# A change to a kernel

A Trainium2 kernel in raw Bass. Each change is traced through the code before it is run; then its result is given, and at the end why.

## The inputs

The reference program's inputs, by name, type and shape:

~~~text
L0_attn_x: float32 [2, 1024, 128]
L0_attn_ln1_w: float32 [128]
L0_attn_ln2_w: float32 [128]
L0_attn_time_decay: float32 [128]
L0_attn_time_first: float32 [128]
L0_attn_time_mix_k: float32 [128]
L0_attn_time_mix_v: float32 [128]
L0_attn_time_mix_r: float32 [128]
L0_attn_W_key: float32 [128, 128]
L0_attn_W_value: float32 [128, 128]
L0_attn_W_recept: float32 [128, 128]
L0_attn_W_out: float32 [128, 128]
L0_attn_time_mix_k2: float32 [128]
L0_attn_time_mix_r2: float32 [128]
L0_attn_W_key2: float32 [128, 512]
L0_attn_W_value2: float32 [512, 128]
L0_attn_W_recept2: float32 [128, 128]
L0_ffn_wg: float32 [128, 8]
L0_ffn_w1: float32 [8, 128, 512]
L0_ffn_b1: float32 [8, 512]
L0_ffn_w2: float32 [8, 512, 128]
L0_ffn_b2: float32 [8, 128]
L1_attn_qk_w: float32 [128, 128]
L1_attn_qk_b: float32 [128]
L1_attn_v_w: float32 [128, 128]
L1_attn_v_b: float32 [128]
L1_attn_hash_a: float32 [10]
L1_ffn_Wg: float32 [8, 128, 512]
L1_ffn_Wu: float32 [8, 128, 512]
L1_ffn_Wd: float32 [8, 512, 128]
~~~

## The kernel

This version passes the check below. Parts that the changes do not touch are left out, as marked.

~~~python
import math
from contextlib import ExitStack
import concourse.bass as bass
from concourse import mybir
ALU = mybir.AluOpType
ACT = mybir.ActivationFunctionType
AX = mybir.AxisListType
F32 = mybir.dt.float32
F16 = mybir.dt.float16
F32R = mybir.dt.float32r
P = 128
B, T, C = 2, 1024, 128
N = B * T
NT = N // P
CH = 512
NC = N // CH
TPC = CH // P
CPB = T // CH
E = 8
H = 512
HC = H // P
TOPK = 2
CAP = TOPK * N // E
HEADS = 16
DH = C // HEADS
HPG = 4
HG = HEADS // HPG
NG = B * HG
GT = T // P
AUG = P // HPG
HASH = DH + 2
U_HASH = 0.75
MASK = 10000.0
SAFE_SCORE = 60.0
RMS_EPS = 1e-6
LN_EPS = 1e-5
WKV_EPS = 1e-8
CLIP = 20.0
W_SCALE = 256.0
LN1, LN2, DECAY, FIRST, MIXK, MIXV, MIXR, MIXK2, MIXR2, B1 = range(10)
NCOLS = B1 + E * HC
class Shared:
    pass
def schedule(chunks, order):
    return [(s - p, p) for s in range(chunks + len(order) - 1) for p in order if 0 <= s - p < chunks]
def chain(eng, sem, count=None):
    count = [0] if count is None else count
    def link(ins):
        count[0] += 1
        ins.then_inc(sem, 1)
        eng.wait_ge(sem, count[0])
    return link
def shifted(buf, c):
    b, o = c // CPB, 1 + (c % CPB) * CH
    return buf[:, b, o:o + CH], buf[:, b, o - 1:o - 1 + CH]
def scale_raw(nc, pool, g, e):
    if e < E:
        pool.wait_ge(g.raw0_in[e // 2], 64)
        nc.gpsimd.tensor_scalar(g.raw0[:, e, :], g.raw0[:, e, :], W_SCALE, 1.0, ALU.mult, ALU.mult).then_inc(g.raw0_scaled, 1)
    if e >= 1:
        pool.wait_ge(g.w0h_ready, e)
        nc.gpsimd.tensor_tensor(g.w0l[:, e - 1, :], g.raw0[:, e - 1, :], g.w0h[:, e - 1, :], ALU.subtract)
def high_part(nc, act, g, e):
    act.wait_ge(g.raw0_scaled, e + 1)
    nc.scalar.activation(g.w0h[:, e, :], g.raw0[:, e, :], ACT.Copy).then_inc(g.w0h_ready, 1)
def time_mix(nc, g, a):
    with ExitStack() as ctx:
        def sb(name, shape, dt=F32):
            return ctx.enter_context(nc.sbuf_tensor(name, shape, dt))
        def sem(name):
            return ctx.enter_context(nc.semaphore(name))
# ... lines 72 to 90 left out
        pb = g.pb
        tr_bank = lambda c: pb[:, c % 2, :]
        k_ps, v_ps, r_ps = pb[:, 2, :], pb[:, 3, :], pb[:, 4, :]
        out_bank = lambda c: pb[:, 5 + c % 2, :]
        x_in = [sem(f"x_in{c}") for c in range(NC)]
        rows_in = sem("rows_in")
# ... lines 97 to 122 left out
            def load_x(c):
                sp.dma_start(g.x0[:, c * TPC:(c + 1) * TPC, :], a.x_tiles[:, c * TPC:(c + 1) * TPC, :]).then_inc(x_in[c], 16)
# ... lines 125 to 193 left out
        def _(dve):
# ... lines 195 to 198 left out
            for c, phase in plan:
                h, sh = shifted(hT, c)
                if phase == 0:
# ... lines 202 to 204 left out
                    if c == 0:
# ... lines 206 to 208 left out
                        link(nc.vector.tensor_scalar(ew[:, 3:4], ew[:, 0:1], -1.0, -CLIP, ALU.mult, ALU.max))
                        nc.vector.tensor_scalar(ew[:, 1:2], ew[:, 3:4], CLIP, None, ALU.min).then_inc(wclip_ready, 1)
                if phase == 2:
                    dve.wait_ge(hT_ready, c + 1)
# ... lines 213 to 286 left out
def channel_mix(nc, g, a):
    with ExitStack() as ctx:
        def sb(name, shape, dt=F32):
            return ctx.enter_context(nc.sbuf_tensor(name, shape, dt))
        def sem(name):
            return ctx.enter_context(nc.semaphore(name))
# ... lines 293 to 311 left out
        pb = g.pb
        tr_bank = lambda c: pb[:, c % 2, :]
        key_bank = lambda n: pb[:, 2 + n % 2, :]
        r_ps = pb[:, 4, :]
        val_bank = lambda c: pb[:, 5 + c % 2, :]
        w_in = sem("cm_w_in")
        ss_ready = sem("cm_ss_ready")
# ... lines 319 to 340 left out
        def _(sp):
            sp.dma_start(w_k[:, :], a.W_key2).then_inc(w_in, 16)
            sp.dma_start(w_v[:, :, :], a.W_value2.rearrange("(k p) c -> p k c", p=P)).then_inc(w_in, 16)
            sp.dma_start(w_r[:, :], a.W_recept2).then_inc(w_in, 16)
        @block.gpsimd
        def _(pool):
            for c, phase in plan:
                if phase == 0:
                    t = slice(c * TPC, (c + 1) * TPC)
                    pool.wait_ge(ms_ready, c + 1)
                    nc.gpsimd.tensor_tensor(rstd[:, t], ms[:, t], g.minus_half[:, 0:TPC], ALU.pow).then_inc(rstd_ready, 1)
                    scale_raw(nc, pool, g, NC + c)
                if phase == 4:
                    pool.wait_ge(vare_ready, c + 1)
                    nc.gpsimd.tensor_tensor(rs[:, c % 2, :], vare[:, c % 2, :], g.minus_half[:, 0:TPC], ALU.pow).then_inc(rs_ready, 1)
            scale_raw(nc, pool, g, E)
# ... lines 357 to 382 left out
        def _(dve):
# ... lines 384 to 386 left out
            for c, phase in plan:
# ... lines 388 to 392 left out
                if phase == 1:
# ... lines 394 to 396 left out
                    for i in range(TPC):
                        t = c * TPC + i
                        last = nc.vector.tensor_scalar(hx[:, c % 2, i, :], g.x1[:, t, :], rstd[:, t:t + 1], None, ALU.mult)
                    last.then_inc(hx_ready, 1)
                if phase == 2:
# ... lines 402 to 417 left out
                if phase == 4:
# ... lines 419 to 433 left out
                    if c >= 2:
                        dve.wait_ge(rs_ready, c - 1)
                    nc.vector.tensor_scalar(vare[:, c % 2, :], mv[:, c % 2, :, 1], LN_EPS, None, ALU.add).then_inc(vare_ready, 1)
                if phase == 5:
                    dve.wait_ge(rs_ready, c + 1)
# ... lines 439 to 478 left out
def route(nc, g, a):
    with ExitStack() as ctx:
        def sb(name, shape, dt=F32):
            return ctx.enter_context(nc.sbuf_tensor(name, shape, dt))
        def sem(name):
            return ctx.enter_context(nc.semaphore(name))
# ... lines 485 to 504 left out
        pb = g.pb
        tr_bank = lambda c: pb[:, c % 2, :]
        logit_ps = pb[:, 2, 0:NT * E].rearrange("p (t e) -> p t e", e=E)
        within_ps = pb[:, 3, 0:E * TOPK * NT]
        total_ps = pb[:, 3, 256:256 + E * TOPK * NT]
        bias_bank = lambda c: pb[:, 4 + c % 2, :]
        w_in = sem("ro_w_in")
        turned = sem("ro_turned")
# ... lines 513 to 529 left out
        def _(sp):
            sp.dma_start(w_g[:, :], a.wg).then_inc(w_in, 16)
            sp.dma_start(b2[:, :], a.b2).then_inc(w_in, 16)
        @block.gpsimd
        def _(pool):
            nc.gpsimd.memset(upper[:, :], 1.0).then_inc(consts_ready, 1)
            nc.gpsimd.memset(ones[:, :], 1.0).then_inc(consts_ready, 1)
            nc.gpsimd.memset(resets[:, :, :], 1.0).then_inc(consts_ready, 1)
            nc.gpsimd.iota(rank[:, :, :], pattern=[[0, NT], [-1, E]], base=E, channel_multiplier=0,
                           allow_small_or_imprecise_dtypes=True).then_inc(consts_ready, 1)
            pool.wait_ge(consts_ready, 4)
            nc.gpsimd.affine_select(out=upper[:, :], in_=upper[:, :], compare_op=ALU.is_ge, fill=0.0,
                                    base=0, pattern=[[1, P]], channel_multiplier=-1).then_inc(consts_ready, 1)
            nc.gpsimd.memset(resets[:, :, 0:1], 0.0).then_inc(consts_ready, 1)
        @block.scalar
        def _(act):
            for c in range(NC):
                cols = slice(c * CH, (c + 1) * CH)
                act.wait_ge(turned, c + 1)
                nc.scalar.activation(xT[:, cols], tr_bank(c), ACT.Copy).then_inc(xT_ready, 1)
                nc.scalar.activation(g.xh[:, cols], tr_bank(c), ACT.Copy).then_inc(xh_ready, 1)
            act.wait_ge(gap_ready, 1)
            nc.scalar.activation(egap[:, :], gap[:, :], ACT.Exp).then_inc(egap_ready, 1)
            for c in range(NC):
                act.wait_ge(gate_turned, c + 1)
                nc.scalar.activation(gT[:, c * CH:(c + 1) * CH], tr_bank(c)[0:E, :], ACT.Copy).then_inc(gT_ready, 1)
        @block.vector
        def _(dve):
# ... lines 558 to 577 left out
            dve.wait_ge(counts_ready, 1)
            flat = lambda buf: buf[:, :, :, :].rearrange("p e k t -> p (e k t)")
            link(nc.vector.tensor_tensor_scan(flat(upto), resets[:, :, :].rearrange("p e n -> p (e n)"), total_ps, 0.0,
                                              ALU.mult, ALU.add))
# ... lines 582 to 585 left out
            dve.wait_ge(egap_ready, 1)
            link(nc.vector.tensor_scalar(esum[:, :], egap[:, :], 1.0, None, ALU.add))
            link(nc.vector.reciprocal(wk[:, 0, :], esum[:, :]))
            link(nc.vector.tensor_tensor(wk[:, 1, :], egap[:, :], wk[:, 0, :], ALU.mult))
# ... lines 590 to 594 left out
            dve.wait_ge(gate_ready, 1)
            link(nc.vector.tensor_scalar(g.gate_down[:, :, :], g.gate[:, :, :], 1.0 / W_SCALE, None, ALU.mult))
            for c in range(NC):
                cols = slice(c * CH, (c + 1) * CH)
# ... lines 599 to 640 left out
def experts(nc, g, a):
    with ExitStack() as ctx:
        def sb(name, shape, dt=F32):
            return ctx.enter_context(nc.sbuf_tensor(name, shape, dt))
        def sem(name):
            return ctx.enter_context(nc.semaphore(name))
        RING = 4
# ... lines 648 to 651 left out
        pb = g.pb
        hid_bank = lambda n: pb[:, n % RING, :]
        out_bank = lambda c: pb[:, 4 + c % 2, :]
        hid_ready = sem("ex_hid_ready")
        b1_ready = sem("ex_b1_ready")
# ... lines 657 to 661 left out
        def chunks(step, e, final):
            for c in range(NC):
                if c < NC - 1:
                    step(0, e, c + 1)
                elif not final:
                    step(0, e + 1, 0)
                step(1, e, c)
        def every_expert(eng, step):
            step(0, 0, 0)
            with eng.Fori(0, E - 1) as e:
                chunks(step, e, False)
            chunks(step, E - 1, True)
        @block.tensor
        def _(pe):
            def step(layer, e, c):
                q = e * NC + c
                if layer == 0:
                    x = slice(c * CH, (c + 1) * CH)
                    for k in range(HC):
                        pe.wait_ge(hh_ready, q * HC + k + 1)
                        w = slice(k * P, (k + 1) * P)
                        for i, (lhs, rhs) in enumerate(((g.w0h, g.xh), (g.w0h, g.xl), (g.w0l, g.xh))):
                            last = nc.tensor.matmul(hid_bank(k), lhs[:, bass.ds(e, 1), w], rhs[:, x], start=(i == 0), stop=(i == 2))
                        last.then_inc(hid_ready, 1)
                else:
                    pe.wait_ge(hl_ready, q * HC + (RING + HC))
                    pe.wait_ge(out_used, q + 1)
                    for i in range(TPC):
                        tok = slice(i * P, (i + 1) * P)
                        for k in range(HC):
                            w2 = slice(H + k * P, H + (k + 1) * P)
                            for j, (lhs, rhs) in enumerate(((hh, g.w0h), (hh, g.w0l), (hl, g.w0h))):
                                last = nc.tensor.matmul(out_bank(c)[:, tok], lhs[:, c % 2, k, tok], rhs[:, bass.ds(e, 1), w2],
                                                        start=(k == 0 and j == 0), stop=(k == HC - 1 and j == 2))
                    last.then_inc(out_ready, 1)
            pe.sem_inc(out_ready, 2)
# ... lines 698 to 700 left out
            def step(layer, e, c):
                if layer == 0:
                    q = e * NC + c
                    act.wait_ge(b1_ready, e + 1)
                    act.wait_ge(out_ready, q + 1)
                    for k in range(HC):
                        n = q * HC + k
                        b1 = b1_now[:, k:k + 1]
                        act.wait_ge(hid_ready, n + 1)
                        act.wait_ge(hl_ready, n + 1)
                        nc.scalar.activation(h32[:, k, :], hid_bank(k), ACT.Relu, scale=1.0 / W_SCALE, bias=b1)
                        nc.scalar.activation(hh[:, c % 2, k, :], hid_bank(k), ACT.Relu, scale=1.0 / W_SCALE,
                                             bias=b1).then_inc(hh_ready, 1)
# ... lines 714 to 716 left out
        def _(dve):
            def step(layer, e, c):
                q = e * NC + c
                if layer == 0:
                    if c == 0:
                        dve.wait_ge(hh_ready, q * HC + RING)
                        nc.vector.tensor_scalar(b1_now[:, :], g.cols[:, bass.ds(e * HC + B1, HC)], 1.0, None, ALU.mult).then_inc(b1_ready, 1)
                    for k in range(HC):
                        dve.wait_ge(hh_ready, q * HC + (k + 1 + RING))
                        nc.vector.tensor_tensor(hl[:, c % 2, k, :], h32[:, k, :], hh[:, c % 2, k, :], ALU.subtract).then_inc(hl_ready, 1)
                else:
                    dve.wait_ge(out_ready, q + 3)
                    for i in range(TPC):
                        t = c * TPC + i
                        last = nc.vector.scalar_tensor_tensor(
                            out=g.moe[:, t, :], in0=out_bank(c)[:, i * C:(i + 1) * C], scalar=g.gate_down_flat[:, bass.ds(e * NT + t, 1)],
                            in1=g.moe[:, t, :], op0=ALU.mult, op1=ALU.add)
                    last.then_inc(out_used, 1)
# ... lines 735 to 737 left out
def project(nc, g, a, m, ctx):
    stage = Shared()
    def sb(name, shape, dt=F32):
        return ctx.enter_context(nc.sbuf_tensor(name, shape, dt))
    def sem(name):
        return ctx.enter_context(nc.semaphore(name))
    NB = 2 * C + HASH
# ... lines 745 to 770 left out
    pb = g.pb
    tr_bank = lambda c: pb[:, c % 2, :]
    qkv_ps = lambda c: pb[:, 2 + 2 * (c % 2):4 + 2 * (c % 2), :].rearrange("p a n -> p (a n)").rearrange("p (t m) -> p t m", m=2 * C)
    w_in = sem("pj_w_in")
    brow_in = sem("pj_brow_in")
# ... lines 776 to 797 left out
    def of_chunk(buf, c):
        b, t0 = c // CPB, (c % CPB) * TPC
        part = buf[:, b * HG:(b + 1) * HG, t0:t0 + TPC]
        return part.rearrange("p g t h d -> p g (t h) d") if len(buf.shape) == 5 else part.rearrange("p g t h -> p g (t h)")
    def sync(sp):
        sp.dma_start(w_raw[:, 0, :], a.qk_w).then_inc(w_in, 16)
        sp.dma_start(w_raw[:, 1, :], a.v_w).then_inc(w_in, 16)
        for lo, v in ((0, a.qk_b), (C, a.v_b), (2 * C, a.hash_a)):
            sp.dma_start(brow[:, lo:lo + v.shape[0]], v.rearrange("(a n) -> a n", a=1)).then_inc(brow_in, 16)
    def gpsimd(pool):
# ... lines 808 to 811 left out
        for c, phase in late_plan:
# ... lines 813 to 815 left out
            if phase == 3:
                pool.wait_ge(qkv_used, c + 1)
                weights = bcast[:, 2 * C:2 * C + DH].rearrange("p (g n d) -> p g n d", g=1, n=1)
                nc.gpsimd.tensor_tensor(of_chunk(hashed, c), of_chunk(g.q, c), weights.broadcast_to([P, HG, TPC * HPG, DH]),
                                        ALU.mult).then_inc(hashed_ready, 1)
        heads = lambda buf: buf.rearrange("p g h -> p (g h)")
        clear_sides(nc, pool, m)
        pool.wait_ge(mx_ready, 1)
# ... lines 824 to 827 left out
    def scalar(act):
        for c, phase in late_plan:
            if phase == 2:
                act.wait_ge(turned, c + 1)
                if c >= 2:
                    act.wait_ge(qkv_ready, c - 1)
                nc.scalar.activation(xT[:, c % 2, :], tr_bank(c), ACT.Copy).then_inc(xT_ready, 1)
            if phase == 3:
                act.wait_ge(qkv_used, c + 1)
                nc.scalar.activation(of_chunk(squares, c), of_chunk(g.q, c), ACT.Square).then_inc(squares_ready, 1)
    def vector(dve):
        link = chain(dve, dve_step)
        for c, phase in plan:
            rows = slice(c * TPC, (c + 1) * TPC)
            if phase == 0:
# ... lines 843 to 847 left out
                link(last)
                nc.vector.tensor_scalar(vare[:, c % 2, :], mv[:, c % 2, :, 1], LN_EPS, None, ALU.add).then_inc(vare_ready, 1)
            if phase == 1:
                dve.wait_ge(rs_ready, c + 1)
# ... lines 852 to 863 left out
            if phase == 3:
# ... lines 865 to 872 left out
                last.then_inc(qkv_used, 1)
        every = lambda buf: buf[:, :, :, :].rearrange("p g t h -> p (g t h)")
        rowsof = lambda buf: buf[:, :, :, :, :].rearrange("p g t h d -> p (g t h) d")
        per_head = lambda buf: buf.rearrange("p g (o h) -> p g o h", o=1).broadcast_to([P, NG, GT, HPG])
        dve.wait_ge(squares_ready, NC)
        link(nc.vector.tensor_reduce(every(nsq), rowsof(squares), AX.X, ALU.add))
# ... lines 879 to 881 left out
        dve.wait_ge(mxall_ready, 1)
        link(nc.vector.tensor_scalar(sc[:, 0, :, :], mxall[:, :, :], 1e-24, None, ALU.max))
        link(nc.vector.reciprocal(sc[:, 2, :, :], sc[:, 0, :, :]))
        nc.vector.tensor_scalar(sc[:, 1, :, :], sc[:, 2, :, :], U_HASH ** 2, None, ALU.mult).then_inc(s2_ready, 1)
        link(nc.vector.tensor_reduce(longest[:, :], mxall[:, :, :].rearrange("p g h -> p (g h)"), AX.X, ALU.max))
        nc.vector.tensor_scalar(g.large[:, :], longest[:, :], SAFE_SCORE * DH ** 0.5, None, ALU.is_gt).then_inc(m.large_ready, 1)
        link(nc.vector.tensor_scalar(every(hq), every(qa), 0.0, None, ALU.is_ge))
        link(nc.vector.tensor_scalar(every(g.qbit), every(hq), 2.0, -1.0, ALU.mult, ALU.add))
        dve.wait_ge(s2_ready, 1)
        link(nc.vector.tensor_tensor(nsq2[:, :, :, :], nsq[:, :, :, :], per_head(sc[:, 1, :, :]), ALU.mult))
        link(nc.vector.tensor_tensor(every(tmp), every(nsq2), every(nsq2), ALU.mult))
        for i, part in enumerate((nsq2, tmp)):
            link(nc.vector.tensor_scalar(every(part), every(part), -1.0, 0.5, ALU.mult, ALU.add))
            link(nc.vector.tensor_scalar(every(part), every(part), bcast[:, 2 * C + DH + i:2 * C + DH + i + 1], None, ALU.mult))
        link(nc.vector.tensor_tensor(every(tmp), every(tmp), every(nsq2), ALU.add))
        dve.wait_ge(s_ready, 1)
        link(nc.vector.tensor_tensor(pk[:, :, :, :], qa[:, :, :, :], per_head(sc[:, 0, :, :]), ALU.mult))
        link(nc.vector.tensor_tensor(every(pk), every(pk), every(tmp), ALU.add))
        nc.vector.tensor_scalar(every(hk), every(pk), 0.0, None, ALU.is_ge).then_inc(hk_ready, 1)
        dve.wait_ge(hk_ready, 1)
        link(nc.vector.tensor_scalar(every(g.kbit), every(hk), MASK, -MASK / 2, ALU.mult, ALU.add))
# ... lines 903 to 941 left out
def one_group(buf, G):
    if len(buf.shape) == 5:
        return buf[:, bass.ds(G, 1), :, :, :].rearrange("p o t h d -> p (o t h) d")
    return buf[:, bass.ds(G, 1), :, :].rearrange("p o t (h d) -> p (o t h) d", d=1)
def side_rows(buf, lo, n):
    return buf[:, :, :, lo:lo + n].rearrange("p t h d -> p (t h) d")
def clear_sides(nc, pool, m):
    nc.gpsimd.memset(m.qs[:, :, :, :], 0.0).then_inc(m.cleared, 1)
    nc.gpsimd.memset(m.ks[:, :, :, :], 0.0).then_inc(m.cleared, 1)
    nc.gpsimd.memset(m.va[:, :, :, :, :], 0.0).then_inc(m.cleared, 1)
    pool.wait_ge(m.cleared, 3)
    nc.gpsimd.memset(m.qs[:, :, :, 0:1], 1.0).then_inc(m.cleared, 1)
    nc.gpsimd.memset(m.ks[:, :, :, 0:1], -MASK / 2).then_inc(m.cleared, 1)
    nc.gpsimd.memset(m.ks[:, :, :, 2:4], 1.0).then_inc(m.cleared, 1)
    nc.gpsimd.memset(m.va[:, :, :, :, DH:DH + 1], 1.0).then_inc(m.cleared, 1)
def write_sides(nc, dve, g, G, qs, ks, scaled, step, ready, with_lift):
    flat = scaled[:, :, :, :].rearrange("p t h d -> p (t h) d")
    nc.vector.tensor_copy(side_rows(ks, 1, 1), one_group(g.kbit, G))
    nc.vector.tensor_copy(side_rows(qs, 1, 1), one_group(g.qbit, G))
    nc.vector.tensor_scalar(flat, one_group(g.q, G), DH ** -0.5, None, ALU.mult)
    if with_lift:
        nc.vector.tensor_copy(side_rows(qs, 2, 1).bitcast(F32R), one_group(g.lift, G))
# ... lines 964 to 973 left out
def maxima(nc, g, a, m, ctx):
    stage = Shared()
    def sb(name, shape, dt=F32):
        return ctx.enter_context(nc.sbuf_tensor(name, shape, dt))
    def sem(name):
        return ctx.enter_context(nc.semaphore(name))
# ... lines 980 to 982 left out
    pb = g.pb
    place = lambda i: pb[:, 2 * i:2 * i + 2, :].rearrange("p a n -> p (a n)")
    USES = GT * HPG
    step = sem("mx_step")
# ... lines 987 to 992 left out
    def vector(dve):
        dve.wait_ge(m.cleared, 7)
        dve.wait_ge(m.large_ready, 1)
        large = dve.value_load(g.large[0:1, 0:1])
        with dve.If(large > 0):
            with dve.Fori(0, NG) as G:
                write_sides(nc, dve, g, G, qs, ks, scaled, step, sides_ready, False)
                dve.wait_ge(turned, 2 * G + 2)
                nc.vector.tensor_copy(qT, place(2))
                nc.vector.tensor_copy(kT, place(3)).then_inc(taken, 1)
                for t in range(GT):
                    for h in range(HPG):
                        n = t * HPG + h
                        dve.wait_ge(s_ready, G * USES + (n + 1))
                        nc.vector.tensor_reduce(peak[:, t, h:h + 1], place(n % 2), AX.X, ALU.max).then_inc(peak_ready, 1)
                dve.wait_ge(peak_ready, G * USES + USES)
                nc.vector.tensor_scalar(one_group(g.lift, G), peak[:, :, :].rearrange("p t (h d) -> p (t h) d", d=1),
                                        -1.0, None, ALU.mult).then_inc(lift_ready, 1)
                dve.wait_ge(lift_ready, G + 1)
    def tensor(pe):
        pe.wait_ge(m.large_ready, 1)
        large = pe.value_load(g.large[0:1, 0:1])
        with pe.If(large > 0):
            with pe.Fori(0, NG) as G:
                pe.wait_ge(sides_ready, G + 1)
                for i, side in enumerate((qs, ks)):
# ... lines 1019 to 1023 left out
                for t in range(GT):
                    for h in range(HPG):
                        n = t * HPG + h
                        if n >= 2:
                            pe.wait_ge(peak_ready, G * USES + (n - 1))
                        part = slice(h * AUG, (h + 1) * AUG)
                        for half in range(2):
                            cols = slice(half * CH, (half + 1) * CH)
                            last = nc.tensor.matmul(place(n % 2)[:, cols], qT[part, t * P:(t + 1) * P], kT[part, cols],
                                                    start=True, stop=True)
                        last.then_inc(s_ready, 1)
# ... lines 1035 to 1037 left out
def attend(nc, g, a, m, ctx, following):
    stage = Shared()
    def sb(name, shape, dt=F32):
        return ctx.enter_context(nc.sbuf_tensor(name, shape, dt))
    def sem(name):
        return ctx.enter_context(nc.semaphore(name))
# ... lines 1044 to 1047 left out
    pb = g.pb
    ring = lambda pos: pb[:, 2 * (pos % 3):2 * (pos % 3) + 2, :].rearrange("p a n -> p (a n)")
    pv_ps = pb[:, 6:8, :].rearrange("p a n -> p (a n)")
    prep_ready = sem("at_prep_ready")
# ... lines 1052 to 1071 left out
    POS = {kind: pos for pos, (kind, n) in enumerate(uses) if kind != "S"}
    LEN = 36
    def place_free(eng, G, pos, first, last):
        back = pos - 3
        if back < 0:
# ... lines 1077 to 1079 left out
            G = G - 1
# ... lines 1081 to 1083 left out
        if kind == "S":
            eng.wait_ge(exp_done, G * (GT * HPG) + (n + 1))
        if kind == "O" and not first:
            eng.wait_ge(o_ready, G)
        if kind == "Q" and not last:
            eng.wait_ge(qT_ready, G + 2)
        if kind == "Q" and last:
            eng.wait_ge(following.xh_ready, 1)
        if kind == "K" and not last:
            eng.wait_ge(kT_ready, G + 2)
    def take_out(dve, G, turned_ps):
        out = turned_ps.rearrange("p (t h r) -> p t h r", t=GT, h=HPG)
        dve.wait_ge(o_turned, G + 1)
        nc.vector.reciprocal(rden[:, :, :].rearrange("p t (h o) -> p t h o", o=1), out[:, :, :, DH:DH + 1]).then_inc(rden_ready, 1)
        dve.wait_ge(rden_ready, G + 1)
        rows = lambda buf: buf.rearrange("p t h d -> p (t h) d")
        nc.vector.tensor_tensor(
            g.ctx[:, bass.ds(G, 1), :, :, :].rearrange("p o t h d -> p (o t h) d"),
            rows(out[:, :, :, 0:DH]),
            rden[:, :, :].rearrange("p t (h o) -> p (t h) o", o=1).broadcast_to([P, GT * HPG, DH]), ALU.mult).then_inc(o_ready, 1)
    def turn_out(pe, G, to):
        pe.wait_ge(oT_ready, G + 1)
        for t in range(GT):
            last = nc.tensor.transpose(to[:, t * P:(t + 1) * P], oT[:, t * P:(t + 1) * P], g.ident[:, :])
        last.then_inc(o_turned, 1)
    def groups(eng, group):
        group(0, 0, True, False)
        with eng.Fori(0, (NG - 2) // 2) as i:
            group(2 * i + 1, 1, False, False)
            group(2 * i + 2, 0, False, False)
        group(NG - 1, 1, False, True)
    def sync(sp):
        for e in range(E):
            if e >= 2:
                sp.wait_ge(raw1_used, e - 1)
            for i, src in enumerate((a.Wg[e], a.Wu[e])):
                sp.dma_start(raw1[:, e % 2, i * H:(i + 1) * H], src).then_inc(raw1_in[e % 2], 16)
            sp.dma_start(raw1[:, e % 2, 2 * H:3 * H].rearrange("p (k c) -> p k c", k=HC),
                         a.Wd[e].rearrange("(k p) c -> p k c", p=P)).then_inc(raw1_in[e % 2], 16)
    def scalar(act):
        def group(G, par, first, last):
            for pos, (kind, n) in enumerate(uses):
                if kind == "S":
                    kt = n // HPG
                    act.wait_ge(s_ready, G * (GT * HPG) + (n + 1))
                    if n % HPG == 0 and not (first and kt < 2):
                        act.wait_ge(pv_done, G * GT + (kt - 1))
                    nc.scalar.activation(ex[:, kt % 2, n % HPG, :], ring(pos), ACT.Exp).then_inc(exp_done, 1)
                if kind == "Q" and last:
                    following.take_x(act, 0, ring(pos)[:, 0:CH])
        groups(act, group)
    def vector(dve):
        def prepare(G, par, first):
            if not first:
                dve.wait_ge(k_turned, G)
            nc.vector.tensor_copy(va[:, par, :, :, 0:DH].rearrange("p t h d -> p (t h) d"), one_group(g.v, G))
            write_sides(nc, dve, g, G, qs, ks, scaled, prep_step, prep_ready, True)
        def take_sides(G, par):
            dve.wait_ge(q_turned, G + 1)
            nc.vector.tensor_copy(qT[:, par, :], ring(POS["Q"])).then_inc(qT_ready, 1)
            dve.wait_ge(k_turned, G + 1)
            nc.vector.tensor_copy(kT[:, par, :], ring(POS["K"])).then_inc(kT_ready, 1)
        def take_pv(G):
            dve.wait_ge(pv_done, (G + 1) * GT)
            nc.vector.tensor_copy(oT[:, :], pv_ps).then_inc(oT_ready, 1)
        def split(G, par):
            raw = raw1[:, par, :]
            high, low = (buf[:, bass.ds(G, 1), :].rearrange("p o n -> p (o n)") for buf in (g.w1h, g.w1l))
            dve.wait_ge(raw1_in[par], (G - par) * 24 + 48)
            nc.vector.tensor_scalar(high, raw, W_SCALE, None, ALU.mult).then_inc(high_ready, 1)
            dve.wait_ge(high_ready, G + 1)
            nc.vector.scalar_tensor_tensor(out=low, in0=raw, scalar=W_SCALE, in1=high, op0=ALU.mult,
                                           op1=ALU.subtract).then_inc(raw1_used, 1)
        def group(G, par, first, last):
            if not first:
                take_pv(G - 1)
                take_out(dve, G - 1, ring(POS["O"]))
            if not last:
                prepare(G + 1, 1 - par, False)
                take_sides(G + 1, 1 - par)
            split(G, par)
            if last:
                following.norm_in_stats(dve, 0)
                following.norm_in(dve, 0)
                following.norm_in_stats(dve, 1)
                following.low_x(dve, 0)
        prepare(0, 0, True)
        take_sides(0, 0)
        groups(dve, group)
        take_pv(NG - 1)
    def last_out(dve):
        take_out(dve, NG - 1, pv_ps)
    def tensor(pe):
        def warm(count):
            for _ in range(count):
                nc.tensor.matmul(pv_ps[:, 0:CH], g.ident[:, :], g.x0[:, 0:TPC, :].rearrange("p t c -> p (t c)"), start=True, stop=True)
        def turn(src, kind, done):
            for t in range(GT):
                last = nc.tensor.transpose(ring(POS[kind])[:, t * P:(t + 1) * P],
                                           src[:, t, :, :].rearrange("p h r -> p (h r)"), g.ident[:, :])
            last.then_inc(done, 1)
        def values(G, par, kt, half, first):
            if half == 0:
                pe.wait_ge(exp_done, G * (GT * HPG) + (kt + 1) * HPG)
                if kt == 0 and not first:
                    pe.wait_ge(oT_ready, G)
            for h in range(HPG):
                cols = slice(half * CH, (half + 1) * CH)
                last = nc.tensor.matmul(pv_ps[h * AUG:(h + 1) * AUG, cols], va[:, par, kt, h, :], ex[:, kt % 2, h, cols],
                                        start=(kt == 0), stop=(kt == GT - 1))
            if half == 1:
                last.then_inc(pv_done, 1)
        def group(G, par, first, last_group):
            pe.wait_ge(kT_ready, G + 1)
            pe.wait_ge(qT_ready, G + 1)
            for pos, (kind, n) in enumerate(uses):
                if kind == "S":
                    kt, h = n // HPG, n % HPG
                    place_free(pe, G, pos, first, last_group)
                    part = slice(h * AUG, (h + 1) * AUG)
                    for half in range(2):
                        cols = slice(half * CH, (half + 1) * CH)
                        last = nc.tensor.matmul(ring(pos)[:, cols], kT[part, par, kt * P:(kt + 1) * P], qT[part, par, cols],
                                                start=True, stop=True)
                    last.then_inc(s_ready, 1)
                    if h in (1, 3):
                        if kt >= 1:
                            values(G, par, kt - 1, h // 2, first)
                        elif not first:
                            values(G - 1, 1 - par, GT - 1, h // 2, False)
                        else:
                            warm(1)
                if kind == "O" and not first:
                    place_free(pe, G, pos, first, last_group)
                    turn_out(pe, G - 1, ring(POS["O"]))
                if kind in "QK" and not last_group:
                    place_free(pe, G, pos, first, last_group)
                    if kind == "Q":
                        pe.wait_ge(prep_ready, G + 2)
                    turn(qs if kind == "Q" else ks, kind, q_turned if kind == "Q" else k_turned)
                if kind == "Q" and last_group:
                    place_free(pe, G, pos, first, last_group)
                    following.turn_x(pe, 0, ring(pos)[:, 0:CH])
        warm(3)
        pe.wait_ge(prep_ready, 1)
        turn(qs, "Q", q_turned)
        turn(ks, "K", k_turned)
        warm(1)
        groups(pe, group)
        values(NG - 1, 1, GT - 1, 0, False)
        values(NG - 1, 1, GT - 1, 1, False)
    def turn_last(pe):
        turn_out(pe, NG - 1, pv_ps)
    stage.sync = sync
    stage.scalar = scalar
    stage.last_out = last_out
    stage.turn_last = turn_last
    stage.vector = vector
    stage.tensor = tensor
    return stage
def feed(nc, g, a, m, ctx):
    stage = Shared()
    def sb(name, shape, dt=F32):
        return ctx.enter_context(nc.sbuf_tensor(name, shape, dt))
    def sem(name):
        return ctx.enter_context(nc.semaphore(name))
    LAG = 2
    STEPS = E * HC
    silu, h32, hh, hl, sums = m.silu, m.h32, m.hh, m.hl, m.sums
    eye = sb("fd_eye", [P, P], F16)
    xT, xn, z, y = m.xT, m.xn, m.z, m.y
    stats = sb("fd_stats", [P, TPC, 6])
    mv_in = sb("fd_mv_in", [P, TPC, 2])
    mv_out = sb("fd_mv_out", [P, TPC, 2])
    vare = sb("fd_vare", [P, 2, TPC])
    rs = sb("fd_rs", [P, 2, TPC])
    steps = [0]
    pb = g.pb
    gate_ps = lambda k: pb[:, 2 * (k % 2), :]
    up_ps = lambda k: pb[:, 2 * (k % 2) + 1, :]
    sum_ps = lambda c: pb[:, 4 + c % 2, :]
    turn_ps = pb[:, 6, :]
    eye_ready = sem("fd_eye_ready")
    in_vare_ready = sem("fd_in_vare_ready")
    in_rs_ready = sem("fd_in_rs_ready")
    x_ready = sem("fd_x_ready")
    x_turned = sem("fd_x_turned")
    xT_ready = sem("fd_xT_ready")
    xh_ready = sem("fd_xh_ready")
    xl_ready = sem("fd_xl_ready")
    gate_ready = sem("fd_gate_ready")
    up_ready = sem("fd_up_ready")
    silu_ready = sem("fd_silu_ready")
    h_ready = sem("fd_h_ready")
    hh_ready = sem("fd_hh_ready")
    hl_ready = sem("fd_hl_ready")
    added = sem("fd_added")
    summed = sem("fd_summed")
    sums_ready = sem("fd_sums_ready")
    sums_turned = sem("fd_sums_turned")
    out_vare_ready = sem("fd_out_vare_ready")
    out_rs_ready = sem("fd_out_rs_ready")
    y_ready = sem("fd_y_ready")
    stored = [sem(f"fd_stored{i}") for i in range(2)]
    dve_step = sem("fd_dve_step")
    def whole(eng, step, mid, late):
        for c in range(NC):
            for k in range(HC):
                step(c, 0, k)
            mid(c)
            with eng.Fori(1, E // 2) as e:
                for k in range(HC):
                    step(c, e, k)
            late(c)
            with eng.Fori(E // 2, E) as e:
                for k in range(HC):
                    step(c, e, k)
    def wait(eng, sem, value):
        if not (isinstance(value, int) and value <= 0):
            eng.wait_ge(sem, value)
    def take_x(act, c, ps):
        cols = slice(c * CH, (c + 1) * CH)
        act.wait_ge(x_turned, c + 1)
        if c >= 1:
            act.wait_ge(xl_ready, c)
        nc.scalar.activation(xT[:, :], ps, ACT.Copy).then_inc(xT_ready, 1)
        nc.scalar.activation(g.xh[:, cols], ps, ACT.Copy).then_inc(xh_ready, 1)
    def norm_stats(link, mv, of):
        for i in range(TPC):
            last = nc.vector.bn_stats(stats[:, i, :], of[:, i * C:(i + 1) * C])
        link(last)
        for i in range(TPC):
            last = nc.vector.bn_aggr(mv[:, i, :], stats[:, i, :])
        link(last)
    def norm_in_stats(dve, c):
        link = chain(dve, dve_step, steps)
        b, t0, rows = c // CPB, (c % CPB) * TPC, slice(c * TPC, (c + 1) * TPC)
        zc = z[:, c % 2, :]
        link(nc.vector.tensor_tensor(
            zc.rearrange("p (t g n) -> p t g n", t=TPC, g=HG),
            g.x0[:, rows, :].rearrange("p t (g n) -> p t g n", g=HG),
            g.ctx[:, b * HG:(b + 1) * HG, t0:t0 + TPC, :, :].rearrange("p g t h d -> p t g (h d)"), ALU.add))
        norm_stats(link, mv_in, zc)
        nc.vector.tensor_scalar(vare[:, 0, :], mv_in[:, :, 1], LN_EPS, None, ALU.add).then_inc(in_vare_ready, 1)
    def norm_in(dve, c):
        dve.wait_ge(in_rs_ready, c + 1)
        for i in range(TPC):
            last = nc.vector.tensor_scalar(xn[:, i, :], z[:, c % 2, i * C:(i + 1) * C], mv_in[:, i, 0:1], rs[:, 0, i:i + 1],
                                           ALU.subtract, ALU.mult)
        last.then_inc(x_ready, 1)
    def low_x(dve, c):
        dve.wait_ge(xh_ready, c + 1)
        nc.vector.tensor_tensor(g.xl[:, c * CH:(c + 1) * CH], xT[:, :], g.xh[:, c * CH:(c + 1) * CH],
                                ALU.subtract).then_inc(xl_ready, 1)
    def turn_x(pe, c, ps):
        pe.wait_ge(x_ready, c + 1)
        for i in range(TPC):
            last = nc.tensor.transpose(ps[:, i * P:(i + 1) * P], xn[:, i, :], g.ident[:, :])
        last.then_inc(x_turned, 1)
    def sync(sp):
        for c in range(NC):
            sp.wait_ge(y_ready, c + 1)
            sp.dma_start(a.out_tiles[:, c * TPC:(c + 1) * TPC, :], y[:, c % 2, :, :]).then_inc(stored[c % 2], 16)
        sp.wait_ge(stored[0], 16 * (NC // 2))
        sp.wait_ge(stored[1], 16 * (NC // 2))
    def gpsimd(pool):
        nc.gpsimd.memset(eye[:, :], 0.0).then_inc(eye_ready, 1)
        pool.wait_ge(eye_ready, 1)
        nc.gpsimd.affine_select(out=eye[:, :], in_=eye[:, :], compare_op=ALU.not_equal, fill=W_SCALE,
                                base=0, pattern=[[-1, P]], channel_multiplier=1).then_inc(eye_ready, 1)
        def rsqrt_in(c):
            pool.wait_ge(in_vare_ready, c + 1)
            nc.gpsimd.tensor_tensor(rs[:, 0, :], vare[:, 0, :], g.minus_half[:, 0:TPC], ALU.pow).then_inc(in_rs_ready, 1)
        def rsqrt_out(c):
            pool.wait_ge(out_vare_ready, c + 1)
            nc.gpsimd.tensor_tensor(rs[:, 1, :], vare[:, 1, :], g.minus_half[:, 0:TPC], ALU.pow).then_inc(out_rs_ready, 1)
        rsqrt_in(0)
        rsqrt_in(1)
        for c in range(NC):
            if c >= 1:
                rsqrt_out(c - 1)
            if c < NC - 2:
                rsqrt_in(c + 2)
        rsqrt_out(NC - 1)
    def scalar(act):
        def take_sums(c):
            act.wait_ge(summed, c + 1)
            if c >= 1:
                act.wait_ge(sums_turned, c)
            nc.scalar.activation(sums[:, :], sum_ps(c), ACT.Copy, scale=1.0 / W_SCALE).then_inc(sums_ready, 1)
        def high(n, k):
            act.wait_ge(h_ready, n + 1)
            wait(act, added, n - 2)
            nc.scalar.activation(hh[:, k, :], h32[:, k % 2, :], ACT.Copy).then_inc(hh_ready, 1)
        def step(c, e, k):
            n = c * STEPS + e * HC + k
            act.wait_ge(gate_ready, n + 1)
            wait(act, h_ready, n - 1)
            nc.scalar.activation(silu[:, k % 2, :], gate_ps(k), ACT.Silu, scale=1.0 / W_SCALE).then_inc(silu_ready, 1)
            if not (isinstance(n, int) and n == 0):
                high(n - 1, (k - 1) % HC)
            if c >= 1 and isinstance(e, int) and k == LAG:
                take_sums(c - 1)
        whole(act, step, lambda c: None, lambda c: take_x(act, c + 1, turn_ps) if c < NC - 1 else None)
        high(NC * STEPS - 1, HC - 1)
        take_sums(NC - 1)
    def vector(dve, before):
        link = chain(dve, dve_step, steps)
        def norm_out_stats(c):
            dve.wait_ge(sums_turned, c + 1)
            norm_stats(link, mv_out, sum_ps(c))
            nc.vector.tensor_scalar(vare[:, 1, :], mv_out[:, :, 1], LN_EPS, None, ALU.add).then_inc(out_vare_ready, 1)
        def norm_out(c):
            dve.wait_ge(out_rs_ready, c + 1)
            if c >= 2:
                dve.wait_ge(stored[c % 2], 16)
            for i in range(TPC):
                last = nc.vector.tensor_scalar(y[:, c % 2, i, :], sum_ps(c)[:, i * C:(i + 1) * C], mv_out[:, i, 0:1],
                                               rs[:, 1, i:i + 1], ALU.subtract, ALU.mult)
            last.then_inc(y_ready, 1)
        def low(n, k):
            dve.wait_ge(hh_ready, n + 1)
            wait(dve, added, n - 2)
            nc.vector.tensor_tensor(hl[:, k, :], h32[:, k % 2, :], hh[:, k, :], ALU.subtract).then_inc(hl_ready, 1)
        def step(c, e, k):
            n = c * STEPS + e * HC + k
            dve.wait_ge(up_ready, n + 1)
            dve.wait_ge(silu_ready, n + 1)
            wait(dve, hl_ready, n - 1)
            nc.vector.scalar_tensor_tensor(out=h32[:, k % 2, :], in0=up_ps(k), scalar=1.0 / W_SCALE, in1=silu[:, k % 2, :],
                                           op0=ALU.mult, op1=ALU.mult).then_inc(h_ready, 1)
            if not (isinstance(n, int) and n == 0):
                low(n - 1, (k - 1) % HC)
        def mid(c):
            if c == 0:
                before.last_out(dve)
            if c < NC - 1:
                norm_in(dve, c + 1)
            if c >= 1:
                norm_out_stats(c - 1)
        def late(c):
            if c < NC - 1:
                low_x(dve, c + 1)
            if c < NC - 2:
                norm_in_stats(dve, c + 2)
            if c >= 1:
                norm_out(c - 1)
        whole(dve, step, mid, late)
        low(NC * STEPS - 1, HC - 1)
        norm_out_stats(NC - 1)
        norm_out(NC - 1)
    def tensor(pe, before):
        def begin(c):
            if c >= 2:
                pe.wait_ge(y_ready, c - 1)
            nc.tensor.matmul(sum_ps(c), eye[:, :], g.xh[:, c * CH:(c + 1) * CH], start=True, stop=False, skip_group_check=True)
        def end(c):
            nc.tensor.matmul(sum_ps(c), eye[:, :], g.xl[:, c * CH:(c + 1) * CH], start=False, stop=True,
                             skip_group_check=True).then_inc(summed, 1)
        def turn_sums(c):
            pe.wait_ge(sums_ready, c + 1)
            for i in range(TPC):
                last = nc.tensor.transpose(sum_ps(c)[:, i * P:(i + 1) * P], sums[:, i * P:(i + 1) * P], g.ident[:, :])
            last.then_inc(sums_turned, 1)
        def add(c, e, k, n):
            pe.wait_ge(hl_ready, n + 1)
            wd = slice(2 * H + k * P, 2 * H + (k + 1) * P)
            for w, h in ((g.w1h, hh), (g.w1h, hl), (g.w1l, hh)):
                last = nc.tensor.matmul(sum_ps(c), w[:, bass.ds(e, 1), wd], h[:, k, :], start=False, stop=False,
                                        skip_group_check=True)
            last.then_inc(added, 1)
        def step(c, e, k):
            n = c * STEPS + e * HC + k
            x = slice(c * CH, (c + 1) * CH)
            if isinstance(e, int) and e == 0 and k == 0:
                pe.wait_ge(xl_ready, c + 1)
            wait(pe, silu_ready, n - 1)
            wait(pe, h_ready, n - 1)
            for ps, lo, done in ((gate_ps(k), 0, gate_ready), (up_ps(k), H, up_ready)):
                w = slice(lo + k * P, lo + (k + 1) * P)
                for i, (lhs, rhs) in enumerate(((g.w1h, g.xh), (g.w1h, g.xl), (g.w1l, g.xh))):
                    last = nc.tensor.matmul(ps, lhs[:, bass.ds(e, 1), w], rhs[:, x], start=(i == 0), stop=(i == 2))
                last.then_inc(done, 1)
            if k >= LAG:
                add(c, e, k - LAG, n - LAG)
            elif isinstance(e, int) and e == 0:
                if c >= 1:
                    add(c - 1, E - 1, k - LAG + HC, n - LAG)
                    if k == LAG - 1:
                        end(c - 1)
                        begin(c)
            else:
                add(c, e - 1, k - LAG + HC, n - LAG)
        pe.wait_ge(eye_ready, 2)
        pe.wait_ge(xl_ready, 1)
        begin(0)
        def mid(c):
            if c == 0:
                before.turn_last(pe)
            if c >= 1:
                turn_sums(c - 1)
        def late(c):
            if c < NC - 1:
                turn_x(pe, c + 1, turn_ps)
        whole(pe, step, mid, late)
        for k in range(HC - LAG, HC):
            add(NC - 1, E - 1, k, NC * STEPS - HC + k)
        end(NC - 1)
        turn_sums(NC - 1)
    stage.sync = sync
    stage.gpsimd = gpsimd
    stage.scalar = scalar
    stage.vector = vector
    stage.tensor = tensor
    stage.take_x = take_x
    stage.norm_in_stats = norm_in_stats
    stage.norm_in = norm_in
    stage.low_x = low_x
    stage.turn_x = turn_x
    stage.xh_ready = xh_ready
    return stage
def layer1(nc, g, a):
    with ExitStack() as ctx:
        def sb(name, shape, dt=F32):
            return ctx.enter_context(nc.sbuf_tensor(name, shape, dt))
        m = Shared()
        m.qs = sb("qs", [P, GT, HPG, AUG])
        m.ks = sb("ks", [P, GT, HPG, AUG])
        m.scaled = sb("scaled", [P, GT, HPG, DH])
        m.qT = sb("qT", [P, 2, T], F32R)
        m.kT = sb("kT", [P, 2, T], F32R)
        m.va = sb("va", [P, 2, GT, HPG, AUG])
        m.ex = sb("ex_scores", [P, 2, HPG, T])
        m.cleared = ctx.enter_context(nc.semaphore("cleared"))
        m.large_ready = ctx.enter_context(nc.semaphore("large_ready"))
        m.hh = sb("fd_hh", [P, HC, CH], F16)
        m.hl = sb("fd_hl", [P, HC, CH], F16)
        idle = m.ex[:, :, :, :].rearrange("p a h t -> p (a h t)")
        m.xT_project, m.silu, m.h32 = (idle[:, i * 2 * CH:(i + 1) * 2 * CH].rearrange("p (a n) -> p a n", a=2) for i in range(3))
        m.sums = idle[:, 6 * CH:7 * CH]
        m.w_raw = idle[:, 7 * CH:7 * CH + 2 * C].rearrange("p (a n) -> p a n", a=2)
        m.w_T = idle[:, 8 * CH:8 * CH + 2 * C]
        m.squares = g.x1[:, :, :].rearrange("p t c -> p (t c)").rearrange("p (g t h d) -> p g t h d", g=NG, t=GT, h=HPG)
        m.oT = g.x1[:, 0:GT, :].rearrange("p t c -> p (t c)")
        m.xn = g.x1[:, GT:GT + TPC, :]
        m.xT = g.x1[:, GT + TPC:GT + 2 * TPC, :].rearrange("p t c -> p (t c)")
        m.z = g.moe[:, 0:2 * TPC, :].rearrange("p (a t) c -> p a (t c)", a=2)
        m.y = g.moe[:, 2 * TPC:4 * TPC, :].rearrange("p (a t) c -> p a t c", a=2)
        pj = project(nc, g, a, m, ctx)
        mx = maxima(nc, g, a, m, ctx)
        fd = feed(nc, g, a, m, ctx)
        at = attend(nc, g, a, m, ctx, fd)
        block = ctx.enter_context(nc.Block())
        @block.sync
        def _(sp):
            pj.sync(sp)
            at.sync(sp)
            fd.sync(sp)
        @block.gpsimd
        def _(pool):
            pj.gpsimd(pool)
            fd.gpsimd(pool)
        @block.scalar
        def _(act):
            pj.scalar(act)
            at.scalar(act)
            fd.scalar(act)
        @block.vector
        def _(dve):
            pj.vector(dve)
            mx.vector(dve)
            at.vector(dve)
            fd.vector(dve, at)
        @block.tensor
        def _(pe):
            pj.tensor(pe)
            mx.tensor(pe)
            at.tensor(pe)
            fd.tensor(pe, at)
def mixture0(nc, ctx, g):
    g.w0h = ctx.enter_context(nc.sbuf_tensor("w0h", [P, E, 2 * H], F16))
    g.w0l = ctx.enter_context(nc.sbuf_tensor("w0l", [P, E, 2 * H], F16))
    g.raw0 = ctx.enter_context(nc.sbuf_tensor("raw0", [P, E, 2 * H], F32))
def mixture1(nc, ctx, g):
    g.w1h = ctx.enter_context(nc.sbuf_tensor("w1h", [P, E, 3 * H], F16))
    g.w1l = ctx.enter_context(nc.sbuf_tensor("w1l", [P, E, 3 * H], F16))
def globals_(nc, ctx, g):
    def sb(name, shape, dt=F32):
        return ctx.enter_context(nc.sbuf_tensor(name, shape, dt))
    def sem(name):
        return ctx.enter_context(nc.semaphore(name))
    g.pb = ctx.enter_context(nc.psum_tensor("pb", [P, 8, CH], F32))
    g.x0 = sb("x0", [P, NT, C])
    g.x1 = sb("x1", [P, NT, C])
    g.ident = sb("ident", [P, P])
    g.minus_half = sb("minus_half", [P, NT])
    g.cols = sb("cols", [P, NCOLS])
    g.gate = sb("gate", [P, E, NT])
    g.gate_down = sb("gate_down", [P, E, NT])
    g.gate_down_flat = g.gate_down[:, :, :].rearrange("p e t -> p (e t)")
    g.moe = sb("moe", [P, NT, C])
    g.xh = sb("xh", [P, N], F16)
    g.xl = sb("xl", [P, N], F16)
    g.raw0_scaled = sem("raw0_scaled")
    g.w0h_ready = sem("w0h_ready")
    g.q = sb("q", [P, NG, GT, HPG, DH])
    g.v = sb("v", [P, NG, GT, HPG, DH])
    g.ctx = sb("ctx", [P, NG, GT, HPG, DH])
    g.qbit = sb("qbit", [P, NG, GT, HPG])
    g.kbit = sb("kbit", [P, NG, GT, HPG])
    g.lift = sb("lift", [P, NG, GT, HPG])
    g.large = sb("large", [P, 1], mybir.dt.int32)
    g.raw0_in = [sem(f"raw0_in{i}") for i in range(E // 2)]
    g.cols_ready = sem("cols_ready")
    g.junk_done = sem("junk_done")
_INS = ['L0_attn_x', 'L0_attn_ln1_w', 'L0_attn_ln2_w', 'L0_attn_time_decay', 'L0_attn_time_first', 'L0_attn_time_mix_k',
# ... lines 1600 to 1603 left out
def inputs(a, aps):
    (a.x, a.ln1_w, a.ln2_w, a.decay, a.first, a.mix_k, a.mix_v, a.mix_r, a.W_key, a.W_value, a.W_recept, a.W_out,
     a.mix_k2, a.mix_r2, a.W_key2, a.W_value2, a.W_recept2, a.wg, a.w1, a.b1, a.w2, a.b2, a.qk_w, a.qk_b, a.v_w, a.v_b,
     a.hash_a, a.Wg, a.Wu, a.Wd) = aps
    a.x_tiles = a.x.rearrange("b (t p) c -> p (b t) c", p=P)
def program(nc, *aps):
    with ExitStack() as ctx:
        g, a = Shared(), Shared()
        inputs(a, aps[:-1])
        a.out_tiles = aps[-1].rearrange("b (t p) c -> p (b t) c", p=P)
        globals_(nc, ctx, g)
        with ExitStack() as weights:
            mixture0(nc, weights, g)
            time_mix(nc, g, a)
            channel_mix(nc, g, a)
            route(nc, g, a)
            experts(nc, g, a)
        with ExitStack() as weights:
            mixture1(nc, weights, g)
            layer1(nc, g, a)
_OUTS = [((B, T, C), 'float32')]
def kernel(**inputs):
    import numpy as _np
    import concourse.bacc as _bacc
    from concourse import mybir as _mybir
    from concourse.bass_utils import run_bass_kernel_spmd as _run
    nc = _bacc.Bacc("TRN2", target_bir_lowering=False, num_devices=1)
    arrays, args = {}, []
    for name in _INS:
        a = _np.ascontiguousarray(inputs[name])
        arrays[f"in_{name}_dram"] = a
        args.append(nc.dram_tensor(f"in_{name}_dram", a.shape, _mybir.dt.from_np(a.dtype), kind="ExternalInput").ap())
    for i, (shape, dtype) in enumerate(_OUTS):
        dt = _mybir.dt.from_np(_np.dtype(dtype))
        args.append(nc.dram_tensor(f"out_{i}_dram", shape, dt, kind="ExternalOutput").ap())
# ... lines 1639 to 1642 left out
~~~

## The check

Each version is built for the chip and then run in the instruction-level simulator with its race detector on. The run must end, and the outputs must be finite and agree with the reference within bounds. A version can fail by a data race, a semaphore race, a deadlock, NaN or inf, wrong values, a read of memory that it has not written, or a refusal by the build. The simulator fills memory that was never written with NaN and refuses most reads of bytes that still belong to an earlier tile. The race detector takes semaphore waits and drains, with what follows from them, as order. Queue order serves between TensorE's matmuls and transposes, except in the row-tile case below; on another engine it does not order a compute instruction's write after an earlier compute instruction's read, whatever the distance. It also counts as data races, when nothing orders them, two engines on one PSUM bank and 32-partition quadrant, reads included; two matmuls from different row tiles of one tiling mode into one bank and quadrant; and two Pool instructions in which different Q7 cores both read or both write the same 16 partitions, the cores being counted from each operand's start partition. A wait on an engine's compute instruction covers its earlier compute instructions. Most reads of SBUF or PSUM bytes last written under another tensor's name are refused, padding included.

## Change 1, to the kernel above

~~~diff
--- before.py
+++ after.py
@@ -1286,18 +1286,18 @@
     y_ready = sem("fd_y_ready")
     stored = [sem(f"fd_stored{i}") for i in range(2)]
     dve_step = sem("fd_dve_step")
-    def whole(eng, step, mid, late):
+    def whole(eng, step, beside):
         for c in range(NC):
             for k in range(HC):
                 step(c, 0, k)
-            mid(c)
-            with eng.Fori(1, E // 2) as e:
-                for k in range(HC):
-                    step(c, e, k)
-            late(c)
-            with eng.Fori(E // 2, E) as e:
-                for k in range(HC):
-                    step(c, e, k)
+            for part in range(3):
+                beside(c, part)
+                with eng.Fori(1 + 2 * part, 3 + 2 * part) as e:
+                    for k in range(HC):
+                        step(c, e, k)
+            beside(c, 3)
+            for k in range(HC):
+                step(c, E - 1, k)
     def wait(eng, sem, value):
         if not (isinstance(value, int) and value <= 0):
             eng.wait_ge(sem, value)
@@ -1382,9 +1382,9 @@
             nc.scalar.activation(silu[:, k % 2, :], gate_ps(k), ACT.Silu, scale=1.0 / W_SCALE).then_inc(silu_ready, 1)
             if not (isinstance(n, int) and n == 0):
                 high(n - 1, (k - 1) % HC)
-            if c >= 1 and isinstance(e, int) and k == LAG:
+            if c >= 1 and isinstance(e, int) and e == 0 and k == LAG:
                 take_sums(c - 1)
-        whole(act, step, lambda c: None, lambda c: take_x(act, c + 1, turn_ps) if c < NC - 1 else None)
+        whole(act, step, lambda c, part: take_x(act, c + 1, turn_ps) if part == 2 and c < NC - 1 else None)
         high(NC * STEPS - 1, HC - 1)
         take_sums(NC - 1)
     def vector(dve, before):
@@ -1414,21 +1414,20 @@
                                            op0=ALU.mult, op1=ALU.mult).then_inc(h_ready, 1)
             if not (isinstance(n, int) and n == 0):
                 low(n - 1, (k - 1) % HC)
-        def mid(c):
-            if c == 0:
+        def beside(c, part):
+            if part == 0 and c == 0:
                 before.last_out(dve)
-            if c < NC - 1:
+            if part == 0 and c >= 1:
+                norm_out_stats(c - 1)
+            if part == 1 and c < NC - 1:
                 norm_in(dve, c + 1)
-            if c >= 1:
-                norm_out_stats(c - 1)
-        def late(c):
-            if c < NC - 1:
+            if part == 2 and c >= 1:
+                norm_out(c - 1)
+            if part == 2 and c < NC - 1:
                 low_x(dve, c + 1)
-            if c < NC - 2:
+            if part == 3 and c < NC - 2:
                 norm_in_stats(dve, c + 2)
-            if c >= 1:
-                norm_out(c - 1)
-        whole(dve, step, mid, late)
+        whole(dve, step, beside)
         low(NC * STEPS - 1, HC - 1)
         norm_out_stats(NC - 1)
         norm_out(NC - 1)
@@ -1477,15 +1476,14 @@
         pe.wait_ge(eye_ready, 2)
         pe.wait_ge(xl_ready, 1)
         begin(0)
-        def mid(c):
-            if c == 0:
+        def beside(c, part):
+            if part == 0 and c == 0:
                 before.turn_last(pe)
-            if c >= 1:
+            if part == 0 and c >= 1:
                 turn_sums(c - 1)
-        def late(c):
-            if c < NC - 1:
+            if part == 2 and c < NC - 1:
                 turn_x(pe, c + 1, turn_ps)
-        whole(pe, step, mid, late)
+        whole(pe, step, beside)
         for k in range(HC - LAG, HC):
             add(NC - 1, E - 1, k, NC * STEPS - HC + k)
         end(NC - 1)
~~~

### Trace

1. The diff, hunk by hunk.
- `whole` takes `beside`. Experts 1 to 7 become three `Fori(1 + 2 * part, 3 + 2 * part)` loops plus a static `step(c, E - 1, k)`, with four places for side work.
- ScalarE `step`: the `take_sums` test gains `e == 0`. `take_x` runs at part 2 (bank 6, `xT`, `g.xh`).
- VectorE: `last_out` and `norm_out_stats` go to part 0, `norm_in` to part 1, `norm_out` then `low_x` to part 2, `norm_in_stats` to part 3. These touch `stats`, `mv_in`, `mv_out`, `vare`, `rs`, `z`, `xn`, `y`, banks 4 to 7.
- TensorE: `turn_last` and `turn_sums` at part 0, `turn_x` at part 2.
- No buffer or semaphore is added.

2. Coverage of the loops. Part 0 runs e = 1, 2; part 1 runs 3, 4; part 2 runs 5, 6; then e = 7 is static. With k = 0..3 each chunk makes 32 steps. For c = 0, n runs 0..31; for c = 3, 96..127. The former split, 1..3 and 4..7, gave the same n. Every semaphore with n in its threshold gets the same number of increments.

3. Does an integer e = 7 trip a branch meant for e = 0? On TensorE, `elif isinstance(e, int) and e == 0` rejects 7, so k = 0, 1 take `add(c, e - 1, k - LAG + HC, n - LAG)`: expert 6, k = 2 and 3, n = 26 and 27 for c = 0. That is right. At k = 2, 3 it adds expert 7, k = 0, 1. The next chunk's e = 0, k = 0, 1 adds `add(c - 1, E - 1, ...)` for k = 2, 3, then `end`, `begin`. No contribution is dropped or doubled.

4. On ScalarE, would `take_sums` run twice per chunk? The added `e == 0` keeps it to one. At c = 1 it waits `summed >= 1`, raised by `end(0)` at k = 1 of the same chunk, while ScalarE is at k = 2. TensorE's step k = 1 needs `hl_ready` 32, raised by `low(31)` in VectorE's step n = 32. None of that depends on `take_sums`.

5. The static waits: `wait(eng, sem, value)` skips only integers at or below 0. For e = 7, c = 0, n - 2 is at least 26, so all are emitted. `bass.ds(7, 1)` stays within E = 8 and gives the same operand shape as `bass.ds(0, 1)`.

6. Can `turn_x` block? At c = 0 VectorE reaches part 1 after n = 11 and `norm_in(1)` raises `x_ready` to 2. TensorE reaches part 2 after n = 19 and waits `x_ready >= 2`. VectorE needs earlier gate and up results, among others, to get there. ScalarE at part 2 waits `x_turned >= 2` and `xl_ready >= 1`; the first comes from `turn_x`, the second from the earlier `low_x(0)`. VectorE's `low_x(1)` waits `xh_ready >= 2`. The chain TensorE, ScalarE, VectorE has no return edge: TensorE's n = 19 needs `hl_ready` 18, made before VectorE's part 2.

7. The Pool order is `rsqrt_out(c - 1)` then `rsqrt_in(c + 2)`. VectorE at c = 1:
- part 0 raises `out_vare_ready` to 1;
- part 1 waits `in_rs_ready >= 3`, from `rsqrt_in(2)`, fed by part 3 of c = 0;
- part 2 waits `out_rs_ready >= 1`;
- part 3 raises `in_vare_ready` to 4.

Pool consumes out 0, then in 3, the same order. At c = 3 there is only out 2, and after the loop out 3. No cycle.

8. Is `xn` overwritten while TensorE reads it? `norm_in(2)` at c = 1 follows `low_x(1)`, which waited `xh_ready >= 2`, hence `x_turned >= 2`. `norm_in(1)` follows `low_x(0)` in the same way.

9. `mv_in` and `z`: `norm_in_stats(2)` at part 3 of c = 0 follows `norm_in(1)` at part 1. Between them `low_x(1)` waits on ScalarE, which waited on TensorE, which waited `x_ready >= 2`. That orders the reads before the writes. `vare[:, 0]` was read by Pool before `in_rs_ready` 2, which `norm_in(1)` waited for. Pool's write of `rs[:, 0]` for chunk 2 waits `in_vare_ready >= 3`, raised after `norm_in(1)` finished.

10. `norm_out_stats` now precedes `norm_in`. Are `stats` and `mv_out` safe? `link` waits after each group of `bn_stats` and `bn_aggr`, and `steps` is one shared count, taken in emission order outside all `Fori` bodies. The last `mv_out` reads, `norm_out(c - 2)`, precede a linked VectorE instruction before `bn_aggr` writes it. `vare[:, 1]` was released by `out_rs_ready`, waited for in that `norm_out`. Pool's `rs[:, 1]` write waits `out_vare_ready`, which follows those reads.

11. Banks 6 and 7. TensorE's `turn_last` fills both, and `last_out` reads them at part 0. `turn_x(1)` writes bank 6 only after `x_ready >= 2`, raised after `last_out`. For c = 1, `turn_x(2)` waits `x_ready >= 3`; that `norm_in(2)` came after `low_x(1)` saw `xh_ready >= 2`, so ScalarE's two reads of bank 6 are over.

12. Banks 4 and 5. `norm_out_stats(0)` waits `sums_turned >= 1`; ScalarE's read of bank 4 ended before `turn_sums(0)` through `sums_ready`. During c = 1 TensorE adds only to bank 5. `begin(2)` returns to bank 4 after `y_ready >= 1`, raised in part 2 of c = 1 by `norm_out(0)`. The Trainium skill's PSUM page names the bank and quadrant as the unit to guard, and these semaphores separate the engines there. The open sum is alone in its bank while it accumulates, so no other `start=True` clears its bits.

13. The data needed later: `norm_in_stats(2)` reads `g.ctx` groups 4 to 7. Group 7 is written by `last_out` at part 0, and many completed VectorE waits lie between. `g.xh` and `g.xl` of chunk c + 1 are ready before TensorE passes `xl_ready >= c + 2`. `y` and the `stored` waits keep their order: outputs 2 and 3 wait 16 on their own parity.

14. The riskiest new access is `norm_in_stats(c + 2)` rewriting `mv_in` and `z` after the separated `norm_in(c + 1)`; `dve.wait_ge(xh_ready, c + 1)` inside `low_x` closes it. The next is the static expert 7, closed by the `e == 0` tests. Some lines of the program are left out, but none of the changed functions' bodies. The forecast is that the version runs to its end with the same sums.

Verdict before the run: it passes the check (chance of passing: 94 in 100).

### Result

The version passed the check.

## Why change 1 passed

A near version failed with a data race:

~~~text
RaceCondition: Single-core race (core 0)
READ(ex_scores) without proper synchronization with prior op WRITE(ex_scores) which is Activation instruction #773, but this READ is only synchronized with Activation instructions through #772.
Prior Instruction I-3378 : ACT Activation wait:S[fd_sums_turned]>=1 out=[dt.float32@ex_scores_set+3072:[[8192, 128], [1, 512]]] in=[dt.float32@pb_set+2560:[[4096, 128], [1, 512]], 0, 0.00390625, 0] func=ActivationFunctionType.Copy  update:S[fd_sums_ready]++1
[cut]
~~~

From that version to this one:

~~~diff
--- before.py
+++ after.py
@@ -1383,5 +1383,5 @@
             if not (isinstance(n, int) and n == 0):
                 high(n - 1, (k - 1) % HC)
-            if c >= 1 and isinstance(e, int) and k == LAG:
+            if c >= 1 and isinstance(e, int) and e == 0 and k == LAG:
                 take_sums(c - 1)
         whole(act, step, lambda c, part: take_x(act, c + 1, turn_ps) if part == 2 and c < NC - 1 else None)
~~~

The easiest place to break was the new static `step(c, E - 1, k)`. In the old `whole`, only expert 0 passed an integer `e`, so `isinstance(e, int) and k == LAG` selected one `take_sums` per chunk from c = 1. Expert 7 is now static too, and `e == 0` keeps that count.

The near version lacks that test. At c = 1, e = 7, k = 2, ScalarE repeats `take_sums(0)`, whose only wait, `summed >= 1`, is already met. `sums_ready` thus reaches 2 inside chunk 1. In chunk 2, `turn_sums(1)` waits `sums_ready >= 2`, which no longer covers the real `take_sums(1)`.

The message fits. The unsynchronized write goes to `ex_scores` at offset 3072 = 6 × 512, which is `m.sums`. Its source is `pb` at offset 2560 = 5 × 512, bank 5, hence `sum_ps(1)`, with wait `fd_sums_turned>=1`. The read is covered only through #772, one short of #773. The reader is likely a transpose in `turn_sums(1)`; the message does not name it.

The deciding rule comes from the code: a threshold of c + 1 protects a read only if each chunk increments once. The message shows the failure when this is not so.

On a chip. No chip run of this version is shown, and a pass in the simulator leaves that open.

The trace in hindsight. Step 4 decided it: `e == 0` keeps `take_sums` to one call per chunk. The step did not follow the extra increment to `turn_sums`, but it named the right line.

Step 12 is false at "During c = 1 TensorE adds only to bank 5". At e = 0, k = 0 and 1, `add(c - 1, E - 1, ...)` and `end(0)` still write `sum_ps(0)`, bank 4. `begin(1)` opens bank 5 only after `end(0)`, and `turn_sums(0)` then writes bank 4 again. The waits on `summed`, `sums_ready`, `sums_turned` and `y_ready` still separate the engines there.

The pass settles for the simulator the doubts about the moved `norm_in`, `norm_out` and `turn_x`. No step rested on left-out lines.

To carry over. When a loop iteration is peeled into static code, check each `isinstance(e, int)` test that stood for the first iteration, and recount the increments of every semaphore raised beneath it.
